# A change to a kernel

A Trainium2 kernel in Tile. Each change is traced through the code before it is run; then its result is given, and at the end why.

## The inputs

From the reference program:

~~~python
kernel_name = 'mk_conv_preact_d4_conv_nhwc96_2ac7f2'
~~~

The reference program's inputs, by name, type and shape:

~~~text
x: float32 [8, 64, 64, 96]
L0_conv_in_proj_w: float32 [384, 96]
L0_conv_conv_w: float32 [192, 1, 3, 3]
L0_conv_conv_b: float32 [192]
L0_conv_x_proj_weight: float32 [4, 38, 192]
L0_conv_dt_projs_weight: float32 [4, 192, 6]
L0_conv_dt_projs_bias: float32 [4, 192]
L0_conv_A_logs: float32 [768, 16]
L0_conv_Ds: float32 [768]
L0_conv_ln_gamma: float32 [192]
L0_conv_ln_beta: float32 [192]
L0_conv_out_proj_w: float32 [96, 192]
L1_conv_in_proj_w: float32 [384, 96]
L1_conv_conv_w: float32 [192, 1, 3, 3]
L1_conv_conv_b: float32 [192]
L1_conv_x_proj_w: float32 [4, 38, 192]
L1_conv_A_logs: float32 [4, 6]
L1_conv_Ds: float32 [4, 6, 32]
L1_conv_dt_bias: float32 [4, 6]
L1_conv_ln_w: float32 [192]
L1_conv_ln_b: float32 [192]
L1_conv_out_proj_w: float32 [96, 192]
L2_conv_in_proj_w: float32 [384, 96]
L2_conv_conv_w: float32 [192, 1, 3, 3]
L2_conv_conv_b: float32 [192]
L2_conv_x_proj_weight: float32 [4, 38, 192]
L2_conv_dt_projs_weight: float32 [4, 192, 6]
L2_conv_dt_projs_bias: float32 [4, 192]
L2_conv_A_logs: float32 [768, 16]
L2_conv_Ds: float32 [768]
L2_conv_out_norm_w: float32 [192]
L2_conv_out_norm_b: float32 [192]
L2_conv_out_proj_w: float32 [96, 192]
L3_conv_W1: float32 [384, 96]
L3_conv_b1: float32 [384]
L3_conv_W2: float32 [96, 384]
L3_conv_b2: float32 [96]
L3_conv_coef: float32 [384, 3]
~~~

## The kernel

This version passes the check below. Parts that the changes do not touch are left out, as marked.

~~~python
from contextlib import ExitStack
import numpy as np
import concourse.bass as bass
import concourse.tile as tile
from concourse import mybir
from concourse._compat import with_exitstack
F32 = mybir.dt.float32
AF = mybir.ActivationFunctionType
ALU = mybir.AluOpType
PSUM = bass.MemoryType.PSUM
DRAM = bass.MemoryType.DRAM
H = W = 64
L = H * W
DM = 96
NST = 16
RK = 6
XR = RK + 2 * NST
K = 4
LC = 512
NCH = L // LC
SEG = LC + 1
NCG = 6
NSG = 4
Q = 128
NQ = L // Q
HID = 384
C_IN = 0
C_XP = C_IN + 384
C_OUT = C_XP + K * 2 * XR
C_CW = C_OUT + 192
C_CB = C_CW + 18
C_D = C_CB + 2
C_G = C_D + 8
C_B = C_G + 2
C_DTB = C_B + 2
C_ALL = C_DTB + 8
LWC = 6 * RK + 2
K_SEL = 0
K_RED = K_SEL + 128
K_ID = K_RED + 32
K_GRP = K_ID + 128
K_TF = K_GRP + 96
K_TB = K_TF + 128
K_UF = K_TB + 128
K_UB = K_UF + 128
K_LW = K_UB + 128
K_DIA = K_LW + 2 * LWC
K_S6 = K_DIA + 6
K_BLK = K_S6 + 4 * 96
K_UP = K_BLK + 192
K_DN = K_UP + 128
K_ALL = K_DN + 64
# ... lines 53 to 72 left out
):
    nc = tc.nc
    batch = x.shape[0]
    wp = ctx.enter_context(tc.tile_pool(name="weights", bufs=1))
    def resident(name, src, shape):
        t = wp.tile(shape, F32, name=name)
        nc.sync.dma_start(t, src)
        return t
# ... lines 81 to 91 left out
    ident = cst[:, K_ID : K_ID + 128]
    group = cst[:DM, K_GRP : K_GRP + 96]
    zero = wp.tile([128, NSG], F32, name="zero")
    nc.vector.memset(zero, 0.0)
    eps = wp.tile([128, 1], F32, name="eps")
    nc.vector.memset(eps, 1e-5)
    avg = wp.tile([DM, DM], F32, name="avg")
    nc.vector.memset(avg, 1.0 / 192)
    row = wp.tile([128, DM], F32, name="row")
# ... lines 101 to 104 left out
    def skip_sum(name, w):
        d = wp.tile([DM, 2], F32, name=name)
        nc.vector.tensor_add(d, w[:, C_D : C_D + 2], w[:, C_D + 2 : C_D + 4])
        nc.vector.tensor_add(d, d, w[:, C_D + 4 : C_D + 6])
        nc.vector.tensor_add(d, d, w[:, C_D + 6 : C_D + 8])
        return d
# ... lines 111 to 114 left out
    lin = wp.tile([128, 3], F32, name="lin")
    nc.vector.tensor_mul(lin, coef[:, :, 2], b1)
    nc.vector.tensor_add(lin, lin, coef[:, :, 1])
    b2 = wp.tile([128, DM], F32, name="b2")
    wdp = ctx.enter_context(tc.tile_pool(name="delta_weights", bufs=1, space=DRAM))
    with (
        tc.tile_pool(name="setup", bufs=2) as sp,
        tc.tile_pool(name="setup_ps", bufs=1, space=PSUM) as pp,
    ):
        wdts = []
        for i, (dtw, dtx, w) in enumerate(((dt0, dx0, w0s), (dt2, dx2, w2s))):
            left = sp.tile([RK, K * 192], F32, name="left")
            nc.sync.dma_start(left, dtx)
            right = sp.tile([RK, K * 192], F32, name="right")
            nc.sync.dma_start(right, dtw)
            wdt = sp.tile([DM, K, 2, 224], F32, name="wdt")
# ... lines 131 to 135 left out
            for k in range(K):
                pw = pp.tile([DM, 2, 192], F32, name="pw", bufs=2)
                for hf in range(2):
                    nc.tensor.matmul(
                        pw[:, hf, :],
                        left[:, k * 192 + hf * 96 : k * 192 + hf * 96 + 96],
                        right[:, k * 192 : k * 192 + 192],
                        start=True,
                        stop=True,
                    )
                nc.vector.tensor_copy(wdt[:, k, :, :DM], pw[:, :, :DM])
                nc.vector.tensor_copy(wdt[:, k, :, 128:], pw[:, :, DM:])
            wdts.append(wdp.tile([DM, K, 2, 224], F32, name=f"wdt{i}"))
            nc.sync.dma_start(wdts[i], wdt)
        ones = sp.tile([128, 128], F32, name="ones", bufs=1)
        nc.vector.memset(ones, 1.0)
        b3s = sp.tile([128, DM], F32, name="b3s", bufs=1)
        nc.sync.dma_start(b3s, b3.partition_broadcast(128))
        pb = pp.tile([128, DM], F32, name="pb")
        for m in range(3):
            c0 = sp.tile([128, 128], F32, name="c0")
            nc.vector.tensor_scalar_mul(c0, ones, coef[:, m, 0:1])
            nc.tensor.matmul(pb, c0, w2t[:, m, :], start=(m == 0), stop=(m == 2))
        nc.vector.tensor_add(b2, pb, b3s)
    xp = ctx.enter_context(tc.tile_pool(name="residual", bufs=1, space=DRAM))
    sb3 = wp.tile([DM, 2], F32, name="sb3")
    def block(j):
        return slice(j * 512, (j + 1) * 512)
    def group_norm(sp, pp, stats, sb):
        mv = sp.tile([DM, 2], F32, name="mv")
        nc.vector.bn_aggr(mv, stats)
        pm = pp.tile([DM, 512], F32, name="pm", tag="gn")
        nc.tensor.matmul(pm[:, 0:1], group, mv[:, 0:1], start=True, stop=True)
        dev = sp.tile([DM, 1], F32, name="dev")
        nc.vector.tensor_copy(sb[:, 1:2], pm[:, 0:1])
# ... lines 171 to 173 left out
        pv = pp.tile([DM, 512], F32, name="pv", tag="gn")
        nc.tensor.matmul(pv[:, 0:1], group, dev, start=True, stop=True)
        nc.scalar.activation(dev, pv[:, 0:1], AF.Sqrt, bias=eps[:DM])
        nc.vector.reciprocal(sb[:, 0:1], dev)
# ... lines 178 to 180 left out
    def load(pool, xd):
        xs = pool.tile([DM, L], F32, name="xs", bufs=1)
        for j in range(4):
            s = slice(j * 1024, (j + 1) * 1024)
            nc.sync.dma_start(xs[:, s], xd[:, s])
        return xs
    def project(xs, sb, w, y):
        with (
            tc.tile_pool(name="front", bufs=3) as fp,
            tc.tile_pool(name="front_ps", bufs=4, space=PSUM) as pp,
        ):
            for j in range(8):
                xn = fp.tile([DM, 512], F32, name="xn")
                nc.gpsimd.tensor_scalar(
                    xn, xs[:, block(j)], sb[:, 0:1], sb[:, 1:2], ALU.mult, ALU.add
                )
                for hf in range(2):
                    pf = pp.tile([DM, 512], F32, name="pf")
                    nc.tensor.matmul(
                        pf, w[:, C_IN + hf * 96 : C_IN + hf * 96 + 96], xn, start=True, stop=True
                    )
                    nc.scalar.copy(y[:, hf, block(j)], pf)
    def taps(y, rows, hf, acc):
        at, end = rows
        av = acc.rearrange("p (r c) -> p r c", c=64)
        xv = y[:, hf, :].rearrange("p (r c) -> p r c", c=64)
        for tap in (4, 0, 1, 2, 3, 5, 6, 7, 8):
            dy, dx = tap // 3 - 1, tap % 3 - 1
            r0, r1 = max(at, -dy), min(end, 64 - dy)
            c0, c1 = max(0, -dx), min(64, 64 - dx)
            src = xv[:, r0 + dy : r1 + dy, c0 + dx : c1 + dx]
            yield tap, src, av[:, r0 - at : r1 - at, c0:c1]
    def conv(w, y, u, rows, hf):
        out = u[:, hf, rows[0] * 64 : rows[1] * 64]
        for tap, src, dst in taps(y, rows, hf, out):
            cw = w[:, C_CW + hf * 9 + tap : C_CW + hf * 9 + tap + 1]
            if tap == 4:
                nc.vector.tensor_scalar_mul(dst, src, cw)
            else:
                nc.vector.scalar_tensor_tensor(dst, src, cw, dst, ALU.mult, ALU.add)
        silu(w, u, rows, hf, out)
    def diagonals(dg, w):
        for n in range(18):
            nc.gpsimd.tensor_scalar_mul(
                dg[:, n, :], ident[:DM, :DM], w[:, C_CW + n : C_CW + n + 1]
            )
    def conv_pe(dg, y, j, hf, acc):
        for tap, src, dst in taps(y, (8 * j, 8 * j + 8), hf, acc):
            nc.tensor.matmul(dst, dg[:, 9 * hf + tap, :], src, start=(tap == 4), stop=(tap == 8))
    def silu(w, u, rows, hf, acc):
        nc.scalar.activation(
            u[:, hf, rows[0] * 64 : rows[1] * 64],
            acc,
            AF.Silu,
            bias=w[:, C_CB + hf : C_CB + hf + 1],
        )
    def back(xs, xd, w, sb, u, y, stats):
        with (
            tc.tile_pool(name="back", bufs=2) as bp,
            tc.tile_pool(name="back_ps", bufs=2, space=PSUM) as pp,
            tc.tile_pool(name="back_ps1", bufs=1, space=PSUM) as pp1,
            tc.manual_schedule(),
        ):
            live = {}
            def gate(j):
                xn = bp.tile([DM, 512], F32, name="xn")
                nc.gpsimd.tensor_scalar(
                    xn, xs[:, block(j)], sb[:, 0:1], sb[:, 1:2], ALU.mult, ALU.add
                )
                for hf in range(2):
                    pz = pp.tile([DM, 512], F32, name="pz")
                    nc.tensor.matmul(
                        pz,
                        w[:, C_IN + 192 + hf * 96 : C_IN + 288 + hf * 96],
                        xn,
                        start=True,
                        stop=True,
                    )
                    nc.scalar.activation(u[:, hf, block(j)], pz, AF.Silu)
            def centre(j):
                s = block(j)
                pm = pp.tile([DM, 512], F32, name="pm")
                for hf in range(2):
                    nc.tensor.matmul(pm, avg, y[:, hf, s], start=(hf == 0), stop=(hf == 1))
                nc.vector.tensor_sub(
                    y[:, :, s], y[:, :, s], pm.unsqueeze(1).to_broadcast([DM, 2, 512])
                )
                live["sq", j] = sq = bp.tile([DM, 2, 512], F32, name="sq", bufs=4)
                nc.scalar.activation(sq, y[:, :, s], AF.Square)
            def deviation(g):
                pv = pp1.tile([128, 512], F32, name="pv")
# ... lines 272 to 280 left out
                live["rs", g] = rs = bp.tile([128, 512], F32, name="rs")
                nc.scalar.activation(rs, pv, AF.Sqrt, bias=eps)
            def invert(g):
                nc.vector.reciprocal(live["rs", g], live["rs", g])
            def scale(j):
                s, at = block(j), slice(32 * (j % 4), 32 * (j % 4) + 1)
                pr = pp1.tile([DM, 512], F32, name="pr")
                nc.tensor.matmul(pr, row[at, :], live["rs", j // 4][at, :], start=True, stop=True)
                for hf in range(2):
                    nc.vector.scalar_tensor_tensor(
# ... lines 291 to 306 left out
            def finish(j):
                s = block(j)
                po = pp1.tile([DM, 512], F32, name="po")
# ... lines 310 to 330 left out
    def view(t, wh, at, n):
        if not wh:
            return t[:, at : at + n]
        return t.rearrange("p (h w) -> p w h", w=64)[:, at // 64 : (at + n) // 64, :]
    def cut(t, wh):
        return t.rearrange("p (w h) -> p w h", h=64) if wh else t
    def selective_scan(w, wdt, a, d, u, y):
        av4 = a.rearrange("p (k c g) -> p k c g", k=K, c=NCG)
        steps = [
            (k, c)
            for k in range(K)
            for c in (range(NCH) if k < 2 else range(NCH - 1, -1, -1))
        ]
        units = NCG
        weights = {}
        total = len(steps) * units
        with (
            tc.tile_pool(name="dram", bufs=2, space=DRAM) as dp,
            tc.tile_pool(name="chunk", bufs=2) as cp,
            tc.tile_pool(name="soft", bufs=1) as tp,
            tc.tile_pool(name="scan", bufs=3) as gp,
            tc.tile_pool(name="state", bufs=2) as stp,
            tc.tile_pool(name="p_misc", bufs=1, space=PSUM) as pmp,
            tc.tile_pool(name="p_y", bufs=1, space=PSUM) as pyp,
            tc.manual_schedule(),
        ):
            made = {}
            def prepare(i):
# ... lines 359 to 362 left out
                if i in (0, 2, NCH + 2, 2 * NCH + 2):
                    j = (i + NCH - 1) // NCH
                    weights[j] = cp.tile([DM, 2, 224], F32, name="wk")
                    nc.sync.dma_start(weights[j], wdt[:, j])
                pv = pyp.tile([128, LC], F32, name="pv", tag="py")
# ... lines 368 to 372 left out
                raw1 = tp.tile([128, LC], F32, name="raw1")
                nc.scalar.copy(raw1[:DM], pv[:DM])
                pv = pyp.tile([128, LC], F32, name="pv", tag="py")
                for hi in range(2):
# ... lines 377 to 380 left out
                raw0 = tp.tile([128, LC], F32, name="raw0")
                nc.scalar.copy(raw0, pv)
                bcd = dp.tile([32, LC], F32, name="bcd")
                nc.sync.dma_start(bcd, raw0[DM:])
                def copies(at, pool, name):
                    t = pool.tile([128, NSG, LC], F32, name=name)
                    src = bcd[at : at + NST].rearrange("(g n) l -> n g l", n=4)
                    for n in range(4):
                        nc.sync.dma_start(
                            t[32 * n : 32 * n + 32],
                            src[n : n + 1].to_broadcast([32, NSG, LC]),
                        )
                    return t
# ... lines 394 to 399 left out
                dd = dp.tile([192, LC], F32, name="dd")
                def repeat(hf):
                    dx = cp.tile([128, 3, LC], F32, name="dx")
                    src = dd[hf * 96 : hf * 96 + 96].rearrange("(q c) l -> c q l", c=32)
                    for n in range(4):
                        nc.sync.dma_start(dx[32 * n : 32 * n + 32], src)
                    m["dx"].append(dx)
# ... lines 407 to 412 left out
                du = tp.tile([DM, 2, LC], F32, name="du")
                for hf in range(2):
                    nc.gpsimd.tensor_mul(cut(du[:, hf, :], wh), cut(delta[hf], wh), uv[hf])
                m["du"] = du
                dud = dp.tile([32, 2, LC], F32, name="dud")
                nc.sync.dma_start(dud, du[64:96])
                m["du2"] = du2 = tp.tile([128, 2, LC], F32, name="du2")
# ... lines 420 to 423 left out
            def groups(t):
                return t[:, 1:].rearrange("p (g s) -> p g s", s=SEG)[:, :, :LC]
            def places(t, n, rev):
                return t[:, rev : n * SEG + rev].rearrange("p (g s) -> p g s", s=SEG)[
                    :, :, SEG - 1 if rev else 0
                ]
            def enter(t):
                i, n = t // units, t % units
                k, c = steps[i]
                first = c == (0 if k < 2 else NCH - 1)
                db = gp.tile([128, NSG * SEG + 1], F32, name="db")
                src = zero if first else states[i - 1][:, NSG * n : NSG * n + NSG]
                nc.scalar.copy(places(db, NSG, int(k >= 2)), src)
                made[i]["db", n] = db
            def spread(t):
                m, n = made[t // units], t % units
                rows = slice(32 * (n % 3), 32 * (n % 3) + 32)
                m["pu"] = pu = pmp.tile([128, LC], F32, name="pu", tag="misc")
                nc.tensor.matmul(pu, sel[rows, :], m["du"][rows, n // 3, :], start=True, stop=True)
            def with_b(t):
                m, n = made[t // units], t % units
                pool = n % 3 == 2
                (nc.gpsimd if pool else nc.vector).tensor_mul(
                    groups(m["db", n]),
                    (m["du2"][:, n // 3, :] if pool else m["pu"])
                    .unsqueeze(1)
                    .to_broadcast([128, NSG, LC]),
                    m["b"],
                )
            def decays(t, p):
                i, n = t // units, t % units
                k, _ = steps[i]
                dst = das[p][:, 1:].rearrange("p (g s) -> p g s", s=SEG)
                for g in range(2):
                    gs = 2 * p + g
                    nc.scalar.activation(
                        dst[:, g, :LC],
                        made[i]["dx"][n // 3][:, n % 3, :],
                        AF.Exp,
                        scale=av4[:, k, n, gs : gs + 1],
                    )
            def scan(t, p):
                i, n = t // units, t % units
                k, _ = steps[i]
                rev = int(k >= 2)
                way = slice(None, None, -1) if rev else slice(None)
                at = slice(2 * p * SEG + rev, 2 * (p + 1) * SEG + rev)
                if p == 0:
                    made[i]["h", n] = gp.tile([128, NSG * SEG + 1], F32, name="h", bufs=5)
# ... lines 473 to 480 left out
            def leave(t, more):
                i, n = t // units, t % units
                k, _ = steps[i]
                h = groups(made[i]["h", n])
                if n == 0:
                    states[i] = stp.tile([128, NCG * NSG], F32, name="state")
                nc.scalar.copy(
                    states[i][:, NSG * n : NSG * n + NSG], h[:, :, 0 if k >= 2 else LC - 1]
                )
                if more:
                    prepare_part(i + 1)
                nc.gpsimd.tensor_mul(h, h, made[i]["c"])
            def total_y(i, hf):
                k, c = steps[i]
                wh = k % 2 == 1
                py = pyp.tile([128, LC], F32, name="py", tag="py")[:DM]
                nc.tensor.matmul(
                    py,
                    skip[:, hf, :] if k == 0 else ident[:DM, :DM],
                    view((u if k == 0 else y)[:, hf, :], wh, c * LC, LC),
                    start=True,
                    stop=False,
                )
# ... lines 504 to 515 left out
            def prepare_part(i):
                if i < len(steps):
                    if i not in going:
                        going[i] = prepare(i)
                    next(going[i], None)
            dg = cp.tile([128, NSG, LC], F32, name="c").rearrange("p a b -> p (a b)")
            dg = dg[:DM, : 18 * DM].rearrange("p (n m) -> p n m", n=18)
            diagonals(dg, w)
            skip = tp.tile([DM, 2, DM], F32, name="skip")
            for hf in range(2):
                nc.gpsimd.tensor_scalar_mul(skip[:, hf, :], ident[:DM, :DM], d[:, hf : hf + 1])
            with tc.tile_pool(name="p_conv", bufs=2, space=PSUM) as pvp:
                def conv_block(n):
                    acc = pvp.tile([DM, 2, LC], F32, name="acc")
                    for hf in range(2):
                        conv_pe(dg, y, n, hf, acc[:, hf, :])
                    return n, acc
                def silu_block(n, acc):
                    for hf in range(2):
                        silu(w, u, (8 * n, 8 * n + 8), hf, acc[:, hf, :])
# ... lines 536 to 553 left out
            with tc.tile_pool(name="p_da", bufs=1, space=PSUM) as pap:
                das = [pap.tile([128, 2 * SEG + 1], F32, name=f"da{p}") for p in range(2)]
# ... lines 556 to 565 left out
                for t in range(total + 2):
# ... lines 567 to 584 left out
                    if n % 3 == 1 and t > 1:
                        nc.scalar.copy(*sums)
                    elif n == 0:
                        prepare_part(i + 1)
# ... lines 589 to 601 left out
    def chunked_scan(w, d, u, y):
        xproj = w[:, C_XP : C_XP + K * 2 * XR].rearrange("p (k j r) -> p k j r", k=K, j=2)
        yr = y.rearrange("p j (h w) -> p j w h", w=64)
        with tc.tile_pool(name="both", bufs=1) as bo, tc.tile_pool(name="bcd", bufs=1, space=DRAM) as bdp:
            cc = bo.tile([128, K_UP - K_TF], F32, name="cc")
            nc.sync.dma_start(cc, consts[:, K_TF:K_UP])
            lw_fixed = cc[:, K_LW - K_TF : K_DIA - K_TF].rearrange("p (i r) -> p i r", i=2)
            lw = bo.tile([128, 2, NQ, LWC], F32, name="lw")
            for i in range(2):
                (nc.gpsimd.tensor_copy if i else nc.vector.tensor_copy)(
                    lw[:, i, :, :], lw_fixed[:, i : i + 1, :].to_broadcast([128, NQ, LWC])
                )
            bts = [bo.tile([DM, 4 * Q], F32, name=f"bt{n}") for n in range(2)]
            for bt in bts:
                nc.gpsimd.memset(bt, 0.0)
            bcds = [bdp.tile([32, L], F32, name=f"bcd{k}") for k in range(K)]
            for o in range(2):
                with tc.tile_pool(name="order", bufs=1) as op:
                    chunked_order(o, w, d, xproj, u, y, yr, cc, lw, bts, bcds, op)
    def chunked_order(o, w, d, xproj, u, y, yr, cc, lw, bts, bcds, op):
        def part(at, n):
            return cc[:, at - K_TF : at - K_TF + n]
# ... lines 624 to 627 left out
        same = part(K_BLK, 192)[:DM]
        xt = op.tile([128, NQ, 192], F32, name="xt")
        xd = op.tile([128, NQ, 2, RK + NST], F32, name="xd")
        dt = op.tile([128, NQ, 2, RK], F32, name="dt")
        d_end = op.tile([128, NQ, 2, RK], F32, name="d_end")
        with (
            tc.tile_pool(name="turn", bufs=2) as cp,
            tc.tile_pool(name="pt", bufs=2, space=PSUM) as ptp,
            tc.tile_pool(name="px", bufs=1, space=PSUM) as pxp,
            tc.tile_pool(name="pc", bufs=1, space=PSUM) as pcp,
            tc.tile_pool(name="pr", bufs=2, space=PSUM) as prp,
            tc.tile_pool(name="acc", bufs=2, space=PSUM) as acp,
        ):
            if o == 0:
                dg = cp.tile([DM, 18, DM], F32, name="dg", bufs=1)
                diagonals(dg, w)
                for rows in ((0, 16), (16, 32), (32, 48), (48, 56)):
                    for hf in range(2):
                        conv(w, y, u, rows, hf)
                for hf in range(2):
                    acc = acp.tile([DM, 512], F32, name="acc")
                    conv_pe(dg, y, 7, hf, acc)
                    silu(w, u, (56, 64), hf, acc)
            for j in range(2):
                for i in range(2):
                    k = o + 2 * i
                    pr = prp.tile([128, 4 * Q], F32, name="pr")
# ... lines 655 to 663 left out
                    bcs = cp.tile([128, 4 * Q], F32, name="bcs")
# ... lines 665 to 670 left out
            for c in range(NQ):
                if o == 0:
                    uv = [u[:, hf, c * Q : (c + 1) * Q] for hf in range(2)]
                else:
                    uc = cp.tile([DM, 2, Q], F32, name="uc", bufs=4)
                    nc.gpsimd.tensor_copy(cut(uc[:, 0, :], True), view(u[:, 0, :], True, c * Q, Q))
                    nc.scalar.copy(cut(uc[:, 1, :], True), view(u[:, 1, :], True, c * Q, Q))
                    uv = [uc[:, hf, :] for hf in range(2)]
                pt = ptp.tile([128, 192], F32, name="pt")
                for hf in range(2):
                    nc.tensor.transpose(pt[:, hf * 96 : hf * 96 + 96], uv[hf], ident[:DM, :DM])
                (nc.vector.tensor_copy if c % 2 else nc.scalar.copy)(xt[:, c, :], pt)
                if c % 4 == 0:
                    px = pxp.tile([128, 4, 2, RK + NST], F32, name="px")
# ... lines 685 to 694 left out
            for i in range(2):
                k = o + 2 * i
                bias = r1s[:, k * RK : (k + 1) * RK]
                nc.vector.tensor_add(
                    dt[:, :, i, :],
                    xd[:, :, i, 0:RK],
                    bias.unsqueeze(1).to_broadcast([128, NQ, RK]),
                )
            nc.scalar.activation(dt, dt, AF.Softplus)
            for i in range(2):
# ... lines 705 to 707 left out
                nc.vector.tensor_mul(
                    dt_a, dt[:, :, i, :], a.unsqueeze(1).to_broadcast([128, NQ, RK])
                )
                pe = pcp.tile([128, NQ, RK], F32, name="pe")
                nc.tensor.matmul(pe, past[i], dt_a, start=True, stop=True)
                nc.scalar.activation(d_end[:, :, i, :], pe, AF.Exp)
            nc.vector.tensor_mul(d_end, d_end, dt)
        with (
            tc.tile_pool(name="quad", bufs=3) as qp,
            tc.tile_pool(name="chunk1", bufs=4) as cp,
            tc.tile_pool(name="state1", bufs=3) as stp,
            tc.tile_pool(name="p_quad", bufs=2, space=PSUM) as pqp,
            tc.tile_pool(name="p_seg", bufs=2, space=PSUM) as psg,
            tc.tile_pool(name="p_y", bufs=1, space=PSUM) as pyp,
            tc.tile_pool(name="p_st", bufs=1, space=PSUM) as pst,
            tc.manual_schedule(),
        ):
            quads = {}
            count = [0]
            def quad(i, base):
                m = quads[i, base] = {}
                here = slice(base * Q, (base + 4) * Q)
                src = bcds[o + 2 * i]
                bt = bts[count[0] % 2]
                count[0] += 1
                nc.sync.dma_start(bt[:NST], src[:NST, here])
                cr = qp.tile([DM, 4 * Q], F32, name="cr", bufs=2)
                for h in range(RK):
                    nc.sync.dma_start(cr[NST * h : NST * h + NST], src[NST:, here])
                pl = pqp.tile([128, 2, 256], F32, name="pl", tag="quad")
                for part, at in ((0, RK), (1, 0)):
                    for j in range(4):
                        nc.tensor.matmul(
                            pl[32 * j : 32 * j + 32, part, :Q],
                            lw[:, i, base + j, at : at + 32],
                            tris[i],
                            start=True,
                            stop=True,
                        )
                yield
                m["lr"] = lr = qp.tile([128, 2, Q], F32, name="lr", bufs=4)
                nc.scalar.copy(lr, pl[:, :, :Q])
                m["rr"] = rr = qp.tile([128, RK, Q], F32, name="rr")
                nc.gpsimd.tensor_mul(
                    rr,
                    lr[:, 1:2, :].to_broadcast([128, RK, Q]),
                    heads.unsqueeze(2).to_broadcast([128, RK, Q]),
                )
                yield
                pd = pqp.tile([128, 4, Q], F32, name="pd", tag="quad")
                for j in range(4):
                    nc.tensor.matmul(
                        pd[:DM, j, :], sel6[:, j, :], lr[:, 0, :], start=True, stop=True
                    )
                cb = pqp.tile([128, 4, Q], F32, name="cb", tag="quad")
                for j in range(4):
                    at = slice(j * Q, j * Q + Q)
                    nc.tensor.matmul(cb[:, j, :], bt[:, at], cr[:, at], start=True, stop=True)
                yield
                m["ec"] = ec = qp.tile([DM, 4, Q], F32, name="ec")
                nc.scalar.activation(ec, pd[:DM], AF.Exp)
                m["cbm"] = cbm = qp.tile([128, 4, Q], F32, name="cbm", bufs=4)
                nc.vector.tensor_mul(cbm, cb, tris[i].unsqueeze(1).to_broadcast([128, 4, Q]))
                m["ce"] = ce = qp.tile([DM, 4, Q], F32, name="ce", bufs=4)
                nc.gpsimd.tensor_mul(ce, ec, cr.rearrange("p (j t) -> p j t", j=4))
            items = []
            for n in range(NQ):
# ... lines 775 to 777 left out
            def by_head(v, n):
                return v.unsqueeze(2).to_broadcast([128, RK, n])
            def sums(n):
                for e in (n, n + 1):
                    i, c = items[e]
                    live[e] = it = {"sg": psg.tile([128, 2, 4, Q], F32, name="sg")}
                    if e + 2 < len(items):
                        it["bw"] = bw = cp.tile([128, RK, NST], F32, name="bw")
                        nc.gpsimd.tensor_mul(
                            bw,
                            xd[:, c, i, RK : RK + NST]
                            .unsqueeze(1)
                            .to_broadcast([128, RK, NST]),
                            by_head(d_end[:, c, i, :], NST),
                        )
                for p in range(2):
                    for e in (n, n + 1):
                        i, c = items[e]
                        m, j = quads[i, c - c % 4], c % 4
                        rows = slice(32 * j, 32 * j + 32)
                        nc.tensor.matmul(
                            live[e]["sg"][:, p, :3, :],
                            m["lr"][rows, 0, :],
                            m["rr"][rows, 3 * p : 3 * p + 3, :],
                            start=True,
                            stop=True,
                        )
            def decays(n):
                for e in (n, n + 1):
                    i, c = items[e]
                    it = live[e]
                    it["wt"] = wt = cp.tile([128, RK, Q], F32, name="wt")
# ... lines 810 to 814 left out
                    it["xdt"] = xdt = cp.tile([128, RK, 32], F32, name="xdt")
                    nc.gpsimd.tensor_mul(
                        xdt,
                        xt[:, c, :].rearrange("p (h d) -> p h d", h=RK),
                        by_head(dt[:, c, i, :], 32),
                    )
            def shares(n):
                if "bw" not in live[n]:
                    return
                st = pst.tile([DM, 2, 192], F32, name="st")
                for e in (n, n + 1):
# ... lines 826 to 828 left out
                    nc.tensor.matmul(
                        st[:, i, :],
                        it["bw"].rearrange("p h n -> p (h n)"),
                        xt[:, c, :],
                        start=True,
                        stop=True,
                    )
            def weights(n):
                for e in (n, n + 1):
                    i, c = items[e]
                    m, j, it = quads[i, c - c % 4], c % 4, live[e]
                    nc.vector.tensor_mul(
                        it["wt"],
                        it["wt"],
                        m["cbm"][:, j : j + 1, :].to_broadcast([128, RK, Q]),
                    )
            def advance(n):
                for e in (n, n + 1):
# ... lines 847 to 849 left out
                    if "st" in it:
                        new = stp.tile([DM, 192], F32, name=f"state{i}")
                        if states[i] is None:
                            nc.vector.tensor_mul(new, it["st"], same)
                        else:
                            own = stp.tile([DM, 192], F32, name="own", bufs=1)
                            nc.vector.tensor_mul(own, it["st"], same)
                            last = Q - 1 if i == 0 else 0
                            nc.vector.scalar_tensor_tensor(
                                new,
# ... lines 860 to 866 left out
            def outputs(n):
                py = pyp.tile([DM, 2, 2, Q], F32, name="py")
                for e in (n, n + 1):
# ... lines 870 to 872 left out
                    for hf in range(2):
                        for q in range(3):
                            h = 3 * hf + q
                            nc.tensor.matmul(
                                py[32 * q : 32 * q + 32, i, hf, :],
                                it["xdt"][:, h, :],
                                it["wt"][:, h, :],
                                start=True,
                                stop=it["before"] is None,
                            )
                        if it["before"] is not None:
                            nc.tensor.matmul(
# ... lines 885 to 887 left out
                                start=False,
                                stop=True,
                            )
            def add_y(n):
                for e in (n, n + 1):
                    i, c = items[e]
                    py = live.pop(e)["py"]
                    if o == 0 and e < NQ:
                        for hf in range(2):
                            at = slice(c * Q, c * Q + Q)
                            nc.vector.scalar_tensor_tensor(
                                y[:, hf, at],
# ... lines 900 to 906 left out
                    if o == 0:
                        yv = y[:, :, c * Q : c * Q + Q]
                    else:
                        yv = yr[:, :, 2 * c : 2 * c + 2, :]
                        py = py.rearrange("p j (w h) -> p j w h", h=64)
# ... lines 912 to 919 left out
                def at(f, t):
                    if 0 <= t < NQ:
                        f(2 * t)
# ... lines 923 to 929 left out
                    next(going[key], None)
                at(weights, n + 1)
                at(advance, n + 1)
                at(add_y, n)
    def spectral_layer(xd, sb, dst):
        with tc.tile_pool(name="spec", bufs=1) as lp, tc.tile_pool(name="spec2", bufs=2) as sp:
            xs = load(lp, xd)
            filters = lp.tile([128, 192], F32, name="filters")
            nc.sync.dma_start(filters, consts[:, K_UP:])
            up, down = filters[:64, :128], filters[:, 128:]
            xn = lp.tile([DM, L], F32, name="xn")
            xt = lp.tile([64, 64, DM], F32, name="xt", tag="turn")
            x1 = lp.tile([64, 128, DM], F32, name="x1")
            g = lp.tile([128, 128, DM], F32, name="g")
            with tc.tile_pool(name="ps0", bufs=4, space=PSUM) as pp:
                for j in range(8):
                    s = slice(j * 512, (j + 1) * 512)
                    nc.gpsimd.tensor_scalar(
                        xn[:, s], xs[:, s], sb[:, 0:1], sb[:, 1:2], ALU.mult, ALU.add
                    )
                for h0 in range(0, 64, 4):
                    pt = pp.tile([64, 4, DM], F32, name="pt", tag="t")
                    for i in range(4):
                        nc.tensor.transpose(
                            pt[:, i, :], xn[:, (h0 + i) * 64 : (h0 + i) * 64 + 64], ident[:DM, :DM]
                        )
                    nc.vector.tensor_copy(xt[:, h0 : h0 + 4, :], pt)
                for c0 in range(0, DM, 4):
                    pt = pp.tile([64, 4, 128], F32, name="pt", tag="t")
                    for i in range(4):
                        nc.tensor.matmul(pt[:, i, :], xt[:, :, c0 + i], up, start=True, stop=True)
                    dv = x1[:, :, c0 : c0 + 4].rearrange("p w c -> p c w")
                    if c0 % 8:
                        nc.scalar.copy(dv, pt)
                    else:
                        nc.vector.tensor_copy(dv, pt)
            with (
                tc.tile_pool(name="ps1", bufs=2, space=PSUM) as pp,
                tc.tile_pool(name="ps3", bufs=3, space=PSUM) as ph,
            ):
                for w0_ in range(0, 128, 4):
                    p2 = pp.tile([DM, 4, 128], F32, name="p2")
                    for i in range(4):
                        nc.tensor.matmul(p2[:, i, :], x1[:, w0_ + i, :], up, start=True, stop=True)
                    x2 = sp.tile([DM, 4 * 128], F32, name="x2")
                    nc.scalar.copy(x2, p2.rearrange("p a b -> p (a b)"))
                    f = sp.tile([128, 3, 4 * 128], F32, name="f")
                    for m in range(3):
                        p3 = ph.tile([128, 4 * 128], F32, name="p3")
                        nc.tensor.matmul(
                            p3, w3as[:, m * 128 : (m + 1) * 128], x2, start=True, stop=True
                        )
                        nc.scalar.activation(
# ... lines 983 to 991 left out
                    p4 = pp.tile([128, 4, DM], F32, name="p4")
                    for i in range(4):
                        for m in range(3):
                            nc.tensor.matmul(
                                p4[:, i, :],
                                f[:, m, i * 128 : (i + 1) * 128],
                                w2t[:, m, :],
                                start=(m == 0),
                                stop=(m == 2),
                            )
                    nc.vector.tensor_add(
                        g[:, w0_ : w0_ + 4, :], p4, b2.unsqueeze(1).to_broadcast([128, 4, DM])
                    )
            with tc.tile_pool(name="ps2", bufs=3, space=PSUM) as pp:
                g2 = lp.tile([128, 64, DM], F32, name="g2", tag="turn")
                for c0 in range(0, DM, 8):
                    p5 = pp.tile([128, 8, 64], F32, name="p5")
                    for i in range(8):
                        nc.tensor.matmul(p5[:, i, :], g[:, :, c0 + i], down, start=True, stop=True)
                    dv = g2[:, :, c0 : c0 + 8].rearrange("p h c -> p c h")
                    if c0 % 16:
                        nc.scalar.copy(dv, p5)
                    else:
                        nc.vector.tensor_copy(dv, p5)
                for h0 in range(0, 64, 4):
                    p6 = pp.tile([64, 4, DM], F32, name="p6")
                    nc.tensor.matmul(p6, down, g2[:, h0 : h0 + 4, :], start=True, stop=True)
                    p7 = pp.tile([64, 4, DM], F32, name="p7", bufs=2)
                    for i in range(4):
                        nc.tensor.transpose(
                            p7[:, i, :], xs[:, (h0 + i) * 64 : (h0 + i) * 64 + 64], ident[:DM, :DM]
                        )
                    res = sp.tile([64, 4, DM], F32, name="res")
                    nc.scalar.copy(res, p7)
                    nc.vector.tensor_add(res, res, p6)
                    nc.sync.dma_start(dst[:, h0 : h0 + 4, :], res)
    for b in range(batch):
        xd = xp.tile([DM, L], F32, name="xd")
        layers = (
            (w0s, lambda u, y: selective_scan(w0s, wdts[0], a0s, dsum[0], u, y)),
            (w1s, lambda u, y: chunked_scan(w1s, dsum[1], u, y)),
            (w2s, lambda u, y: selective_scan(w2s, wdts[1], a2s, dsum[2], u, y)),
        )
        with tc.tile_pool(name="layers", bufs=1) as uyp:
            u = uyp.tile([DM, 2, L], F32, name="u")
            y = uyp.tile([DM, 2, L], F32, name="y")
            stats = uyp.tile([DM, 8, 6], F32, name="stats")
            sbs = [uyp.tile([DM, 2], F32, name=f"sb{n}") for n in range(3)] + [sb3]
            for n in range(4):
                with (
                    tc.tile_pool(name="between", bufs=1) as rp,
                    tc.tile_pool(name="gn_ps", bufs=1, space=PSUM) as gp,
                ):
                    if n == 0:
                        xs = rp.tile([DM, L], F32, name="xs")
                        with (
                            tc.tile_pool(name="load", bufs=1) as lp,
                            tc.tile_pool(name="load_ps", bufs=2, space=PSUM) as pp,
                        ):
                            src = x[b : b + 1].rearrange("b h w c -> (b h w) c")
                            src = src.rearrange("(t p) c -> p t c", p=128)
                            tok = lp.tile([128, 32, DM], F32, name="tok")
                            for j in range(4):
                                eng = nc.sync if j % 2 == 0 else nc.scalar
                                eng.dma_start(
                                    tok[:, j * 8 : j * 8 + 8, :], src[:, j * 8 : j * 8 + 8, :]
                                )
                            for j in range(8):
                                pt = pp.tile([DM, 4, 128], F32, name="pt")
                                for i in range(4):
                                    nc.tensor.transpose(pt[:, i, :], tok[:, 4 * j + i, :], ident)
                                nc.scalar.copy(xs[:, block(j)], pt.rearrange("p a b -> p (a b)"))
                                nc.vector.bn_stats(stats[:, j, :], xs[:, block(j)])
                                nc.sync.dma_start(xd[:, block(j)], xs[:, block(j)])
                    else:
                        xs = load(rp, xd)
                        back(xs, xd, layers[n - 1][0], sbs[n - 1], u, y, stats)
                    group_norm(rp, gp, stats, sbs[n])
                    if n < 3:
                        project(xs, sbs[n], layers[n][0], y)
# ... lines 1072 to 1075 left out
def _constants():
# ... lines 1077 to 1092 left out
        c[:, K_S6 + 96 * j : K_S6 + 96 * j + 96] = r == 32 * j + s[:, :96] // NST
    c[:DM, K_BLK : K_BLK + 192] = r[:DM] // NST == np.arange(192)[None, :] // 32
    c[:DM, K_GRP : K_GRP + 96] = (r[:DM] // 3 == s[:, :DM] // 3) / 3.0
    f = np.minimum(m, 128 - m)
    keep_up = np.where(f <= 32, 1.0, 0.0)
    keep_dn = np.where(f < 32, 1.0, np.where(f == 32, 0.5, 0.0))
    wave = np.cos(2 * np.pi * (m[:, None, None] * (m[None, :, None] - m[None, None, :]) % 128) / 128)
    low_up = np.einsum("k,kij->ij", keep_up, wave) / 128
    low_dn = np.einsum("k,kij->ij", keep_dn, wave) / 128
    c[:64, K_UP : K_UP + 128] = 2 * low_up[:, ::2].T
    c[:, K_DN : K_DN + 64] = low_dn[::2, :].T
    return c.astype(np.float32)
def _halves(v):
    v = np.asarray(v)
    lead = v.shape[:-1]
    v = v.reshape(*lead, 2, DM)
    return np.moveaxis(v, -1, 0).reshape(DM, -1)
def _pack(in_proj, conv_w, conv_b, x_proj, ds, gamma, beta, out_proj, dt_bias=None):
    xproj = np.asarray(x_proj).reshape(K, XR, 2, DM).transpose(3, 0, 2, 1).reshape(DM, -1)
    conv = np.asarray(conv_w).reshape(2, DM, 9).transpose(1, 0, 2).reshape(DM, -1)
    parts = [
# ... lines 1114 to 1120 left out
        _halves(beta),
        np.zeros((DM, 8), np.float32) if dt_bias is None else _halves(dt_bias),
    ]
    return np.ascontiguousarray(np.concatenate(parts, axis=1))
def _arrays(inputs):
# ... lines 1126 to 1167 left out
    return {
# ... lines 1169 to 1180 left out
        "w3b": np.ascontiguousarray(w3b),
        "b3": i[p + "b2"],
        "consts": _constants(),
    }
def kernel(**inputs):
# ... lines 1186 to 1189 left out
    for name, a in _arrays(inputs).items():
        a = np.ascontiguousarray(a)
        arrays[f"in_{name}_dram"] = a
        args.append(
            nc.dram_tensor(
# ... lines 1195 to 1198 left out
    args.append(nc.dram_tensor("out_0_dram", shape, F32, kind="ExternalOutput").ap())
    with tile.TileContext(nc) as tc:
        tile_vision_stack(tc, *args)
    r = _run(nc, [arrays], core_ids=[0])
    return r.results[0]["out_0_dram"]
~~~

## The check

Each version is built for the chip and then run in the instruction-level simulator with its race detector on. The run must end, and the outputs must be finite and agree with the reference within bounds. A version can fail by a data race, a semaphore race, a deadlock, NaN or inf, wrong values, a read of memory that it has not written, or a refusal by the build. The simulator fills memory that was never written with NaN and refuses most reads of bytes that still belong to an earlier tile. Tile gives a tile its slot at its first write; tiles of one tag take their slots in the order in which the code first writes them, while other ready work may be reordered; a deadlock over slots is found when the kernel is built.

## Change 1, to the kernel above

~~~diff
--- before.py
+++ after.py
@@ -936,10 +936,16 @@
             xs = load(lp, xd)
             filters = lp.tile([128, 192], F32, name="filters")
             nc.sync.dma_start(filters, consts[:, K_UP:])
-            up, down = filters[:64, :128], filters[:, 128:]
-            xn = lp.tile([DM, L], F32, name="xn")
-            xt = lp.tile([64, 64, DM], F32, name="xt", tag="turn")
-            x1 = lp.tile([64, 128, DM], F32, name="x1")
+            up, down = filters[:, :128], filters[:, 128:]
+            down2 = lp.tile([128, 2, 64], F32, name="down2")
+            nc.gpsimd.tensor_copy(down2, down.unsqueeze(1).to_broadcast([128, 2, 64]))
+            up0 = lp.tile([128, 128], F32, name="up0")
+            nc.gpsimd.memset(up0[64:], 0.0)
+            nc.gpsimd.tensor_copy(up0[:64], up[:64])
+            xn = lp.tile([DM, L + 64], F32, name="xn")
+            nc.gpsimd.memset(xn[:, L:], 0.0)
+            xt = lp.tile([128, 64, DM], F32, name="xt", tag="turn")
+            x1 = lp.tile([128, 64, DM], F32, name="x1")
             g = lp.tile([128, 128, DM], F32, name="g")
             with tc.tile_pool(name="ps0", bufs=4, space=PSUM) as pp:
                 for j in range(8):
@@ -948,29 +954,38 @@
                         xn[:, s], xs[:, s], sb[:, 0:1], sb[:, 1:2], ALU.mult, ALU.add
                     )
                 for h0 in range(0, 64, 4):
-                    pt = pp.tile([64, 4, DM], F32, name="pt", tag="t")
+                    pt = pp.tile([128, 4, DM], F32, name="pt", tag="t")
                     for i in range(4):
                         nc.tensor.transpose(
-                            pt[:, i, :], xn[:, (h0 + i) * 64 : (h0 + i) * 64 + 64], ident[:DM, :DM]
+                            pt[:, i, :], xn[:, (h0 + i) * 64 : (h0 + i) * 64 + 128], ident[:DM, :DM]
                         )
                     nc.vector.tensor_copy(xt[:, h0 : h0 + 4, :], pt)
                 for c0 in range(0, DM, 4):
                     pt = pp.tile([64, 4, 128], F32, name="pt", tag="t")
                     for i in range(4):
-                        nc.tensor.matmul(pt[:, i, :], xt[:, :, c0 + i], up, start=True, stop=True)
+                        nc.tensor.matmul(pt[:, i, :], xt[:, :, c0 + i], up0, start=True, stop=True)
                     dv = x1[:, :, c0 : c0 + 4].rearrange("p w c -> p c w")
-                    if c0 % 8:
-                        nc.scalar.copy(dv, pt)
-                    else:
-                        nc.vector.tensor_copy(dv, pt)
+                    nc.vector.tensor_copy(dv[:64], pt[:, :, :64])
+                    nc.scalar.copy(dv[64:], pt[:, :, 64:])
             with (
                 tc.tile_pool(name="ps1", bufs=2, space=PSUM) as pp,
                 tc.tile_pool(name="ps3", bufs=3, space=PSUM) as ph,
             ):
-                for w0_ in range(0, 128, 4):
-                    p2 = pp.tile([DM, 4, 128], F32, name="p2")
-                    for i in range(4):
-                        nc.tensor.matmul(p2[:, i, :], x1[:, w0_ + i, :], up, start=True, stop=True)
+                for n in range(32):
+                    w0_ = 4 * (n // 2) + 64 * (n % 2)
+                    if n % 2 == 0:
+                        p2s = [pp.tile([DM, 4, 128], F32, name="p2", bufs=3) for _ in range(2)]
+                        for i in range(4):
+                            for j in range(2):
+                                rows = slice(64 * j, 64 * j + 64)
+                                nc.tensor.matmul(
+                                    p2s[j][:, i, :],
+                                    x1[rows, w0_ + i, :],
+                                    up[rows],
+                                    start=True,
+                                    stop=True,
+                                )
+                    p2 = p2s[n % 2]
                     x2 = sp.tile([DM, 4 * 128], F32, name="x2")
                     nc.scalar.copy(x2, p2.rearrange("p a b -> p (a b)"))
                     f = sp.tile([128, 3, 4 * 128], F32, name="f")
@@ -1002,17 +1017,22 @@
                     nc.vector.tensor_add(
                         g[:, w0_ : w0_ + 4, :], p4, b2.unsqueeze(1).to_broadcast([128, 4, DM])
                     )
-            with tc.tile_pool(name="ps2", bufs=3, space=PSUM) as pp:
+            with (
+                tc.tile_pool(name="ps2", bufs=3, space=PSUM) as pp,
+                tc.tile_pool(name="spec4", bufs=5) as rp,
+            ):
                 g2 = lp.tile([128, 64, DM], F32, name="g2", tag="turn")
-                for c0 in range(0, DM, 8):
-                    p5 = pp.tile([128, 8, 64], F32, name="p5")
-                    for i in range(8):
-                        nc.tensor.matmul(p5[:, i, :], g[:, :, c0 + i], down, start=True, stop=True)
-                    dv = g2[:, :, c0 : c0 + 8].rearrange("p h c -> p c h")
-                    if c0 % 16:
-                        nc.scalar.copy(dv, p5)
+                for c0 in range(0, DM, 4):
+                    p5 = pp.tile([128, 4, 2, 64], F32, name="p5")
+                    for i in range(4):
+                        nc.tensor.matmul(
+                            p5[:, i, :, :], g[:, :, c0 + i], down2, start=True, stop=True
+                        )
+                    dv = g2[:, :, c0 : c0 + 4].rearrange("p h c -> p c h")
+                    if c0 % 8:
+                        nc.scalar.copy(dv, p5[:, :, 0, :])
                     else:
-                        nc.vector.tensor_copy(dv, p5)
+                        nc.vector.tensor_copy(dv, p5[:, :, 0, :])
                 for h0 in range(0, 64, 4):
                     p6 = pp.tile([64, 4, DM], F32, name="p6")
                     nc.tensor.matmul(p6, down, g2[:, h0 : h0 + 4, :], start=True, stop=True)
@@ -1021,7 +1041,7 @@
                         nc.tensor.transpose(
                             p7[:, i, :], xs[:, (h0 + i) * 64 : (h0 + i) * 64 + 64], ident[:DM, :DM]
                         )
-                    res = sp.tile([64, 4, DM], F32, name="res")
+                    res = rp.tile([64, 4, DM], F32, name="res")
                     nc.scalar.copy(res, p7)
                     nc.vector.tensor_add(res, res, p6)
                     nc.sync.dma_start(dst[:, h0 : h0 + 4, :], res)
@@ -1099,7 +1119,7 @@
     wave = np.cos(2 * np.pi * (m[:, None, None] * (m[None, :, None] - m[None, None, :]) % 128) / 128)
     low_up = np.einsum("k,kij->ij", keep_up, wave) / 128
     low_dn = np.einsum("k,kij->ij", keep_dn, wave) / 128
-    c[:64, K_UP : K_UP + 128] = 2 * low_up[:, ::2].T
+    c[:, K_UP : K_UP + 128] = np.tile(2 * low_up[:, ::2].T, (2, 1))
     c[:, K_DN : K_DN + 64] = low_dn[::2, :].T
     return c.astype(np.float32)
 def _halves(v):
~~~

### Trace

1. Hunks in order.
- Hunk 1: `up` widens to 128 partitions; new SBUF tiles `down2` [128,2,64] and `up0` [128,128]; `xn` gains 64 zeroed columns; `xt` becomes [128,64,96]; `x1` goes from [64,128,96] to [128,64,96].
- Hunk 2: transposes read 128 columns into `pt` [128,4,96]; first upsample uses `up0`; `pt` is evacuated by a VectorE copy and a ScalarE copy; second upsample uses two row tiles into two `p2` tiles (`bufs=3`); `w0_` is reordered.
- Hunk 3: new pool `spec4` (bufs=5); `p5` becomes [128,4,2,64], fed by `down2`, step 4.
- Hunk 4: `res` comes from `rp`.
- Hunk 5: the constant at `K_UP` is tiled onto 128 rows.

2. Constants. `low_up` is 128×128, `low_up[:, ::2].T` is 64×128, tiled (2,1) gives 128×128, matching `c[:, K_UP : K_UP + 128]`. `filters` takes `consts[:, K_UP:]`, 128+64 = 192 columns. Do other readers see the new rows? `cc` loads `K_TF:K_UP` and stops short of them; the printed slices of `cst` are `K_ID` and `K_GRP`. Rows 64..127 of `up` equal rows 0..63.

3. New tiles. `up0[64:]` is written by `memset`, `up0[:64]` by `tensor_copy(up0[:64], up[:64])`; all 128 rows are written before the matmul. `down2` is written whole from a broadcast source. All operands are SBUF, legal for GpSimd, starting at partition 0 or 64. The GpSimd neighbours are `down2` copy, memset, copy, `xn` memset, then the `tensor_scalar` loop; none reads what another wrote, so the warning about Q7 cores has no case here.

4. Transposes. Does the wide window leave `xn`? h=0 reads columns 0:128, h=31 reads 1984:2112, h=63 reads 4032:4160, and `L + 64` = 4160. Columns 4096:4160 come from `memset(xn[:, L:], 0.0)`. Input [96,128] with `ident[:96,:96]` gives [128,96] = `pt[:, i, :]`; `pt` is 4·96·4 = 1536 B, within a bank. `xt[p,h,c]` holds pixel (h,p) for p<64, and pixel (h+1,p−64) or zero for p≥64, all finite.

5. First upsample. lhsT `xt[:, :, c0+i]` is [128,64], rhs `up0` [128,128], output [64,128] = `pt[:, i, :]`, 2048 B for four. Rows 64..127 contribute finite × 0 = 0, so the value equals the old one. Each matmul has `start=True, stop=True` on its own columns, nothing accumulates.

6. Evacuation. `dv` is [128,4,64] ordered (p,c,w). `dv[:64]` gets `pt[:, :, :64]`, so `x1[h,w,c]` holds upsampled column w. `dv[64:]` gets `pt[:, :, 64:]`, so `x1[64+h,w,c]` holds column 64+w. c0 runs 0..92, so all 96 channels on both halves get written.
Do the two engines collide on the bank? Both read partitions 0..63 of one bank; the Trainium skill's "PSUM — Partial Sum Buffer" counts a ScalarE read against a VectorE read there as a collision, disjoint columns included. Both reads name the same tile `pt` under Tile's scheduling, with no critical section, and Tile serialises same-bank pairs of two engines within one tensor. The pair costs time, not correctness.
Is the partition shift legal? The ScalarE copy reads PSUM partitions 0..63 and writes SBUF partitions 64..127: 64 channels, both starts on a quadrant boundary, each operand with its own start address and partitions from dim 0. The start-partition comparison named in "VectorE: DVE Perf Modes" concerns two SBUF inputs of VectorE instructions, while this has one PSUM input. On a ScalarE shift of 64 itself the Trainium skill does not say; a small build risk remains.

7. Second upsample. n=0: `w0_`=0, reads `x1[rows, 0..3, :]`; `p2s[0]` is columns 0..3, `p2s[1]` columns 64..67. n=1: `w0_`=64, `p2 = p2s[1]`, written to `g[:, 64:68]`, correct. n=16: `w0_`=32; n=17: 96. n=30: `w0_`=60, reads index 60..63 <64; n=31: `w0_`=124, `g[:, 124:128]`. Matmuls are issued only on even n, where `w0_` ≤ 60. All 128 columns of `g` are covered. lhsT [64,96] and rhs `up[rows]` [64,128] both start at partition 64·j, so the row position agrees; step 2 supplies the values of rows 64..127. Lines 983 to 991 are left out.

8. Row tiles and banks. "TensorE: Matmul & The Clock Gate" has different row groups running concurrently, and by "PSUM — Partial Sum Buffer" different row tiles must not access one bank at the same time. j=0 writes `p2s[0]`, j=1 writes `p2s[1]`: two live tiles, 2048 B each, separate banks. On reuse, with three slots: n=0 takes slots 0,1; n=2 takes slot 2 and then slot 0, which passes from row tile 0 to row tile 1. That write waits for the release of the earlier tile, after its `nc.scalar.copy(x2, ...)`, which itself follows the earlier matmuls.

9. Slot deadlock? At n=2, the first tile takes the free slot; the second needs n=0's first tile, released by the `x2` copy of n=0, earlier in program order. At n=4 the first needs n=0's second tile (read at n=1), the second needs n=2's first (read at n=2). Every wait points backwards. Both tiles in the comprehension carry `name="p2"` and are first written in the order j=0, j=1. No cycle.

10. PSUM count. ps0: tag "t", 4 banks. ps1: `p2` 3 + `p4` 2; ps3: `p3` 3; total 8 of 8. Is another PSUM pool open? `gn_ps` sits in a `with` inside the `n` loop; the call of `spectral_layer` is in lines 1072 to 1075, left out. The old count was 2+2+3 = 7 and the old ps2 count is 3+3+2 = 8, so the passing version already had all 8 banks free in this function. ps2 now: `p5` is 4·2·64·4 = 2048 B, still 3+3+2 = 8.

11. Downsample. lhsT `g[:, :, c]` [128,128], rhs `down2` [128,2,64], output [128,2,64], 128 contiguous columns at offset 512·i B. Copy 0 equals the old product. `dv` is [128,4,64], matching `p5[:, :, 0, :]`. c0=0 VectorE, c0=4 ScalarE, c0=92 ScalarE; one reader per tile. `g2` shares tag "turn" with `xt`, both 24576 B, and `xt` is last read in ps0.

12. SBUF per partition. Old `spec`: xs 16384, filters 768, xn 16384, turn 24576, x1 49152, g 49152 = 156416. New: x1 24576, xn 16640, plus 512 + 512 = 133120. `spec4` adds 5·1536 = 7680 while `res` leaves `spec2` (−3072). Net change is about −18.7 KiB. `spec4` opens after `ps2` and closes with it, inside `spec`.

13. `res` is written by the ScalarE copy, updated by the add, read by the DMA; five slots rotate over 16 trips, each reuse behind the DMA that releases it.

14. Weighing. No certain fault was found: indices stay in bounds, every new read has a writer, values match the old path, banks total 8. The riskiest new access is `up[rows]` with `x1[rows, ...]` at partition 64, closed by the `np.tile` line, by `nc.scalar.copy(dv[64:], ...)` and by the separate `p2s` tiles. Residual risk lies in a build refusal of the shifted copy, then in a race report on `pt`. The version should pass.

Verdict before the run: it passes the check (chance of passing: 82 in 100).

### Result

The version passed the check. It also gave the right result on a Trainium2 chip.

## Why change 1 passed

A near version failed with a data race:

~~~text
PsumBankConflict: PSUM bank conflict (core 0): PE WRITE(p2_17575) and the earlier PE WRITE(p2_17575) both use PSUM bank 0, partitions 0-31, and nothing orders them: the earlier instruction is PE instruction #5018 and engine PE is only synchronized with PE instructions through #5017. PSUM collision: two Tensor Engine matmuls from different row tiles (stationary operands at SBUF partitions 0 and 64, tiling mode 64x128) write the same PSUM bank quadrant (partitions 0-95 and 0-95) without ordering. The PE array runs different row tiles of one tiling mode concurrently; on trn2 this is NRT error 1004 (PSUM_COLLISION) at 4 or more fp32 columns per matmul and silently wrong sums at 1-2 columns.
[cut]
~~~

From that version to this one (the hunks that bear on the fault; 2 others are left out):

~~~diff
--- before.py
+++ after.py
@@ -973,16 +972,19 @@
                 tc.tile_pool(name="ps3", bufs=3, space=PSUM) as ph,
             ):
-                for w0_ in range(0, 64, 2):
-                    p2 = pp.tile([DM, 4, 128], F32, name="p2")
-                    for i in range(2):
-                        for j in range(2):
-                            rows = slice(64 * j, 64 * j + 64)
-                            nc.tensor.matmul(
-                                p2[:, 2 * j + i, :],
-                                x1[rows, w0_ + i, :],
-                                up[rows],
-                                start=True,
-                                stop=True,
-                            )
+                for n in range(32):
+                    w0_ = 4 * (n // 2) + 64 * (n % 2)
+                    if n % 2 == 0:
+                        p2s = [pp.tile([DM, 4, 128], F32, name="p2", bufs=3) for _ in range(2)]
+                        for i in range(4):
+                            for j in range(2):
+                                rows = slice(64 * j, 64 * j + 64)
+                                nc.tensor.matmul(
+                                    p2s[j][:, i, :],
+                                    x1[rows, w0_ + i, :],
+                                    up[rows],
+                                    start=True,
+                                    stop=True,
+                                )
+                    p2 = p2s[n % 2]
                     x2 = sp.tile([DM, 4 * 128], F32, name="x2")
                     nc.scalar.copy(x2, p2.rearrange("p a b -> p (a b)"))
~~~

The weakest place is the second upsample. `rows = slice(64 * j, 64 * j + 64)` puts the stationary operand `x1[rows, w0_ + i, :]` at partition 0 or 64, so consecutive matmuls come from two row tiles.

The deciding rule is in the Trainium skill, "PSUM — Partial Sum Buffer": different row tiles cannot access one bank at the same time, and software must keep them apart. The message agrees.

The near version had a single `p2 = pp.tile([DM, 4, 128], F32, name="p2")`, 4·128·4 = 2048 B, one bank, and both row tiles wrote `p2[:, 2 * j + i, :]`. Disjoint columns did not help. The message names the same tile twice, `PE WRITE(p2_17575)`, bank 0, "stationary operands at SBUF partitions 0 and 64", with nothing but queue order between them.

The passing version keeps the same `rows`, `x1` and `up[rows]`. What protects them is `p2s = [... for _ in range(2)]` with `p2s[j][:, i, :]`: each row tile writes its own live tile, hence its own bank. When a slot passes to the other row tile, as at n=2, the write waits for the release after `nc.scalar.copy(x2, ...)`. `bufs=3` fits: 3 `p2` + 2 `p4` + 3 `p3` = 8 banks. The near version on a chip: not run.

The trace in hindsight. One figure was false: step 12's own numbers give 133120 − 156416 + 7680 − 3072 = −18688 B, which is −18.25 KiB and not −18.7 KiB; the sign is right and nothing rests on it. Step 8 decided it: it tied the two row tiles to separate `p2s` tiles and followed slot reuse through the `x2` copy, which is the fault the near version shows. Steps 7 and 10 passed over left-out lines: step 7 lines 983 to 991, which begin inside the `m` loop, step 10 the call of `spectral_layer`, where it leaned on the old count 3+3+2 = 8. The result settles both open doubts: the build accepted `nc.scalar.copy(dv[64:], pt[:, :, 64:])` and the chip run was right, and no race was reported for the two readers of `pt`.

To carry over. When a change puts the stationary operands of separate matmuls of one tiling mode on partition slices such as `x1[rows, ...]` at 0 and 64, check that no two row tiles write one PSUM bank quadrant without ordering, for instance by giving each row tile its own PSUM tile, since disjoint columns of that bank quadrant still collide. Then recount the banks and follow each slot's reuse across row tiles.
